# A change to a kernel

A Trainium2 kernel in raw Bass. Each change is traced through the code before it is run; then its result is given, and at the end why.

## The inputs

From the reference program:

~~~python
kernel_name = 'mk_adj_ffn_d2_adj_r2_b71f40'
~~~

The reference program's inputs, by name, type and shape:

~~~text
x: float32 [32, 256, 128]
adj: float32 [32, 256, 256]
L0_gnn_w_se: float32 [3, 128]
L0_gnn_b_se: float32 [3]
L0_gnn_conv1_w: float32 [128, 128, 1]
L0_gnn_bn1_g: float32 [128]
L0_gnn_bn1_b: float32 [128]
L0_gnn_bn1_m: float32 [128]
L0_gnn_bn1_v: float32 [128]
L0_gnn_conv2_w: float32 [128, 128, 17]
L0_gnn_bn2_g: float32 [128]
L0_gnn_bn2_b: float32 [128]
L0_gnn_bn2_m: float32 [128]
L0_gnn_bn2_v: float32 [128]
L0_gnn_w_msg: float32 [128, 128]
L0_gnn_b_msg: float32 [128]
L0_gnn_w_ih: float32 [384, 256]
L0_gnn_b_ih: float32 [384]
L0_gnn_w_hh: float32 [384, 128]
L0_gnn_b_hh: float32 [384]
L0_ffn_W_in: float32 [128, 644]
L0_ffn_conv_w: float32 [384, 4]
L0_ffn_conv_b: float32 [384]
L0_ffn_dt_bias: float32 [4]
L0_ffn_A_log: float32 [4]
L0_ffn_D: float32 [4]
L0_ffn_norm_w: float32 [256]
L0_ffn_W_out: float32 [256, 128]
L0_ffn_W_lin: float32 [128, 128]
L0_ffn_b_lin: float32 [128]
L1_gnn_weight: float32 [128, 128]
L1_gnn_bias: float32 [128]
L1_ffn_router_w: float32 [8, 128]
L1_ffn_w1: float32 [8, 341, 128]
L1_ffn_w2: float32 [8, 128, 341]
L1_ffn_w3: float32 [8, 341, 128]
~~~

## The kernel

This version passes the check below. Parts that the changes do not touch are left out, as marked.

~~~python
from contextlib import ExitStack
import concourse.bass as bass
from concourse import mybir
F32 = mybir.dt.float32
F32R = mybir.dt.float32r
ACT = mybir.ActivationFunctionType
ALU = mybir.AluOpType
AX = mybir.AxisListType
P = 128
BS = 32
N = 256
T = 4
G = 2
S = T * P
STEPS = BS * N // S
NT = STEPS * T
# ... lines 17 to 23 left out
    def live(self):
        return not isinstance(self.t, int) or 0 <= self.t < self.steps
# ... lines 26 to 34 left out
def need(eng, sem, count):
    if isinstance(count, int) and count <= 0:
        return
    eng.wait_ge(sem, count)
# ... lines 39 to 51 left out
class Phase:
# ... lines 53 to 58 left out
    def sb(self, name, shape, dt=F32):
        return self.ctx.enter_context(self.nc.sbuf_tensor(self.name + name, shape, dt))
    def pair(self, name, shape):
        return Pair(self.sb(name + "_hi", shape, F32R), self.sb(name + "_lo", shape, F32R))
    def psum(self, name, shape):
        return self.ctx.enter_context(self.nc.psum_tensor(self.name + name, shape, F32))
# ... lines 65 to 87 left out
def gnn_phase(nc, x_dram, adjT_dram, adj_dram, w, X, norm, eye):
    TAPS = 17
# ... lines 90 to 92 left out
    MS = M + EVEN - 1
# ... lines 94 to 97 left out
    with ExitStack() as ctx:
# ... lines 99 to 115 left out
        minus_half = sb("minus_half", [P, 4])
# ... lines 117 to 119 left out
        stats = sb("stats", [P, 2, T, 6])
# ... lines 121 to 126 left out
        xs = pair("xs", [P, 2, S])
# ... lines 128 to 130 left out
        hs = pair("hs", [P, G, MS])
# ... lines 132 to 178 left out
        stats_done, mv_done, veps_done, rstd_done = sem("stats_done"), sem("mv_done"), sem("veps_done"), sem("rstd_done")
# ... lines 180 to 187 left out
        dist_done, exp_done, masked, A_split = (sem(s) for s in ("dist_done", "exp_done", "masked", "A_split"))
        conv2_done, v_ready, xc_hi_f, xc_split = (sem(s) for s in ("conv2_done", "v_ready", "xc_hi_f", "xc_split"))
        nmp_done, nmp_hi, nmp_split = sem("nmp_done"), sem("nmp_hi"), sem("nmp_split")
        ghn_done, gh_ready, r_done, z_done, n_done = (sem(s) for s in ("ghn_done", "gh_ready", "r_done", "z_done", "n_done"))
        tr_ready, tz_ready, rg_ready, u_ready, tn_ready, d_ready, g_ready, hT_ready = (
            sem(s) for s in ("tr_ready", "tz_ready", "rg_ready", "u_ready", "tn_ready", "d_ready", "g_ready", "hT_ready"))
        back_done, x_updated = sem("back_done"), sem("x_updated")
# ... lines 195 to 218 left out
        def _(pool):
# ... lines 220 to 242 left out
            def body(s):
# ... lines 244 to 247 left out
                if isinstance(s.t, int) and s.t == 0:
                    pool.wait_ge(w_in[CONV2], 16)
                    taps = stages[CONV2][:].rearrange("p (k d) -> p k d", k=TAPS)
# ... lines 251 to 272 left out
        def _(act):
# ... lines 274 to 282 left out
            def body(s):
# ... lines 284 to 343 left out
                if b.live():
                    act.wait_ge(r_done, b.t + 1)
                    need(act, rg_ready, b.t)
                    act.activation(tr[:], p_r[:], ACT.Tanh, bias=scales[:, 4:5], scale=0.5).then_inc(tr_ready, 1)
                    act.wait_ge(z_done, b.t + 1)
                    need(act, g_ready, b.t)
                    act.activation(tz[:], p_z[:], ACT.Tanh, bias=scales[:, 5:6], scale=0.5).then_inc(tz_ready, 1)
                    act.wait_ge(u_ready, b.t + 1)
                    need(act, hT_ready, b.t)
                    act.activation(tn[:], n_arg[:], ACT.Tanh, bias=vecs[:, B_IH + 2:B_IH + 3]).then_inc(tn_ready, 1)
                if s.live():
                    act.wait_ge(dist_done, s.t + 1)
                    need(act, masked, s.t)
                    act.activation(E[:], p_dist[:], ACT.Exp).then_inc(exp_done, 1)
                    act.wait_ge(rows_in[s.p], 16 * (s.u + 1))
                    for j in range(T):
                        need(act, deg_done, T * s.t + j - 1)
                        act.activation(summed[:, j % 2], adj[:, s.p, j], ACT.Copy, accum_out=norm[:, 0, bass.ds(s.t * T + j, 1)]).then_inc(deg_done, 1)
            run_steps(act, body, 1)
        @block.vector
        def _(dve):
            def body(s):
# ... lines 366 to 379 left out
                if b.live():
                    dve.wait_ge(exp_done, b.t + 1)
                    dve.wait_ge(adj_in[b.p], 16 * (b.u + 1))
                    dve.tensor_tensor(Am[:], E[:], adjT[:, b.p], ALU.mult).then_inc(masked, 1)
                    dve.wait_ge(masked, b.t + 1)
# ... lines 385 to 409 left out
                if a.live():
                    dve.wait_ge(x_hi_f, 2 * (a.t + 1))
                    need(dve, n_done, a.t - 1)
                    dve.tensor_tensor(xs.lo[:, a.p], p_xT[:], xs.hi[:, a.p].bitcast(F32), ALU.subtract).then_inc(x_split, 1)
# ... lines 414 to 421 left out
                if c.live():
                    dve.wait_ge(back_done, c.t + 1)
                    xt = X[:, bass.ts(c.t, T), :].rearrange("p t d -> p (t d)")
                    dve.tensor_tensor(xt, xt, p_back, ALU.add).then_inc(x_updated, 1)
# ... lines 426 to 455 left out
                if b.live():
# ... lines 457 to 459 left out
                    if c.live():
                        dve.wait_ge(x_updated, c.t + 1)
                        need(dve, next_norm, c.t)
                    dve.scalar_tensor_tensor(out=v[:], in0=tr[:], scalar=1.0, in1=gh[:], op0=ALU.add, op1=ALU.mult).then_inc(rg_ready, 1)
                if c.live():
                    if not b.live():
                        dve.wait_ge(x_updated, c.t + 1)
                        need(dve, next_norm, c.t)
                    for j in range(T):
                        dve.bn_stats(next_stats[:, j, :], X[:, c.t * T + j, :]).then_inc(next_stats_done, 1)
# ... lines 470 to 476 left out
                if c.live():
                    if not b.live():
                        dve.wait_ge(next_stats_done, T * (c.t + 1))
                    for j in range(T):
                        dve.bn_aggr(next_mv[:, j, :], next_stats[:, j, :]).then_inc(next_mv_done, 1)
                    dve.wait_ge(next_mv_done, T * (c.t + 1))
                    dve.tensor_copy(norm[:, 1:3, bass.ds(c.t * T, T)], next_mv[:].rearrange("p t k -> p k t")).then_inc(next_norm, 1)
            run_steps(dve, body, 3)
        @block.tensor
        def _(pe):
            pe.wait_ge(eye_in, 16)
            def body(s):
# ... lines 489 to 560 left out
                if b.live():
                    pe.wait_ge(xc_split, b.t + 1)
                    pe.wait_ge(nmp_split, b.t + 1)
                    for k, (bank, done) in enumerate(((p_r, r_done), (p_z, z_done), (p_n, n_done))):
# ... lines 565 to 571 left out
HEADS = 4
HD = 64
DI = HEADS * HD
DS = 64
XBC = DI + 2 * DS
TAPS = 4
DT, NEG_CUM = 0, 1
def mamba_weights(nc, ctx, w):
    shapes = {
        "w_in": ([P, DI + XBC], w["W_in_zx"]),
        "w_outT": ([P, DI], w["W_outT"]),
# ... lines 583 to 585 left out
        "never": ([P, P], w["never"]),
        "b_lin": ([P, P], spread(w["b_lin"])),
    }
    return {name: (ctx.enter_context(nc.sbuf_tensor("m_" + name, shape, F32)), src) for name, (shape, src) in shapes.items()}
def mamba_phase(nc, w, next_weights, X, XT, table, norm, inv, cum_dram, eye):
# ... lines 591 to 597 stand in the diff
        w_in, w_outT, w_lin, vecs, D, never, b_lin = (next_weights[name][0] for name in ("w_in", "w_outT", "w_lin", "vecs", "D", "never", "b_lin"))
        w_dt = sb("w_dt", [P, SEQ_ROWS + P])
        per_row = sb("per_row", [P, 2])
        A_pos = sb("A_pos", [P, 1])
        ones_row = sb("ones_row", [P, N])
        dt_, dA, cum_ = (sb(s, [P, N]) for s in ("dt", "dA", "cum_rows"))
        w_out = sb("w_out", [P, 2, P])
        minus_half, ones, eps = sb("minus_half", [P, T]), sb("ones", [P, 1]), sb("eps", [P, 1])
        cum = sb("cum", [P, 2, HEADS, S])
        late = sb("late", [P, 2, HEADS, G, P])
        c_ = sb("c", [P, 2, 3, G, N])
        xs = sb("xs", [P, 3, 2, S])
        zs = sb("zs", [P, 3, 2, S])
        Bt, Ct = sb("Bt", [DS, 2, S]), sb("Ct", [DS, 2, S])
        xdt = sb("xdt", [P, 2, T, DI])
        dec = sb("dec", [P, G, HEADS, NB])
        W = sb("W", [P, 2, G, HEADS, NB])
        skip = sb("skip", [P, 2, P])
        y2 = sb("y2", [P, 2, 2, S])
        sq = sb("sq", [P, 2, S])
        sqs = sb("sqs", [P, S])
        ms, rs = sb("ms", [P, 2, T]), sb("rs", [P, 2, T])
        stats = sb("stats", [P, T, 6])
        xn = y2[:].rearrange("p a k s -> p (a k s)")[:, 0:3 * S].rearrange("p (b t d) -> p b t d", b=3, t=T)
        logs, rough, vr, vrr = (sqs[:, k * P:(k + 1) * P].rearrange("p (k t) -> p k t", k=2) for k in range(4))
        absu, e_, l_, u_ = (sq[:, k // 2, k % 2 * N:(k % 2 + 1) * N] for k in range(4))
        p_x = ph.psum("p_x", [P, 3, S])
        p_zY = ph.psum("p_zY", [P, 2, S])
        p_hG = ph.psum("p_hG", [P, 2, S])
# ... lines 627 to 632 stand in the diff
        p_turned = [bank.rearrange("p (c d) -> p c d", c=2) for bank in (p_hG[:, 0, 0:N], p_o[:, N:2 * N])]
        names = ("cleared rows_in next_loaded eps_ready ones_ready logs_done rough_done chain inv_ready xn_ready xT_done XT_ready dt_done A_ready "
                 "abs_ready e_ready l_ready u_ready dt_ready dA_ready cum_ready turned_done table_ready written "
                 "consts w2_done w2_ready x_done first_tap taps z_done zs_ready xs_ready B_ready C_ready xh_done xdt_ready G_done "
                 "masked first_late late_biased late_ready dec_ready W_ready Y_done y2_ready sq_ready sqs_ready ss_done ms_ready rs_ready out_done biased x_updated skip_ready stats_done mv_done")
# ... lines 638 to 647 stand in the diff
        def _(sp):
            sp.dma_start(per_row[:], w["dt_rows"]).then_inc(q["rows_in"], 16)
            sp.wait_ge(q["cleared"], 1)
            sp.dma_start(w_dt[:, SEQ_ROWS:P], w["W_dt"]).then_inc(q["rows_in"], 16)
            for dst, src in next_weights.values():
                sp.dma_start(dst[:], src).then_inc(q["next_loaded"], 16)
            sp.wait_ge(q["cum_ready"], 1)
            sp.dma_start(cum_dram.rearrange("h (j l) -> j h l", l=N), cum_[:]).then_inc(q["written"], 16)
# ... lines 656 to 662 stand in the diff
            pool.memset(eps[:], EPS).then_inc(q["eps_ready"], 1)
            pool.memset(w_dt[:], 0.0).then_inc(q["cleared"], 1)
            pool.memset(ones_row[:], 1.0).then_inc(q["ones_ready"], 1)
            pool.memset(minus_half[:], -0.5).then_inc(q["consts"], 1)
            pool.memset(ones[:], 1.0).then_inc(q["consts"], 1)
            pool.wait_ge(q["consts"], 2)
# ... lines 669 to 680 stand in the diff
                    pool.tensor_tensor(rows[:, :, :, 0], rows[:, :, :, 0], triangle, ALU.add).then_inc(q["masked"], 1)
                    if s:
                        pool.wait_ge(q["table_ready"], 4)
                        pool.tensor_tensor(late[:, s % 2], rows[:, :, :, 1], late_bias(s), ALU.add).then_inc(q["late_biased"], 1)
                        pool.wait_ge(q["late_biased"], s)
                        pool.tensor_tensor(late[:, s % 2], late[:, s % 2], triangle, ALU.add).then_inc(q["late_ready"], 1)
                    for half in range(2):
# ... lines 688 to 696 stand in the diff
            act.wait_ge(q["eps_ready"], 1)
            act.activation(logs[:], norm[:, 0:3:2], ACT.Ln, bias=eps[:, 0:1]).then_inc(q["logs_done"], 1)
            act.wait_ge(q["logs_done"], 1)
            act.activation(rough[:], logs[:], ACT.Exp, scale=-0.5).then_inc(q["rough_done"], 1)
            act.wait_ge(q["rows_in"], 16 * 2)
            act.activation(A_pos[:], per_row[:, 1:2], ACT.Exp).then_inc(q["A_ready"], 1)
            def first_taps(s):
                for k in range(3):
                    act.wait_ge(q["x_done"], 3 * s + k + 1)
                    last_tap = k * TAPS + TAPS - 1
                    act.activation(c_[:, s % 2, k], p_x[:, k].rearrange("p (g n) -> p g n", g=G), ACT.Identity, scale=vecs[:, last_tap:last_tap + 1],
                                   bias=vecs[:, 3 * TAPS + k:3 * TAPS + k + 1]).then_inc(q["first_tap"], 1)
            for s in range(STEPS):
# ... lines 710 to 712 left out
            act.activation(absu[:], p_dt, ACT.Abs, bias=per_row[:, 0:1]).then_inc(q["abs_ready"], 1)
            act.wait_ge(q["abs_ready"], 1)
            act.activation(e_[:], absu[:], ACT.Exp, scale=-1.0).then_inc(q["e_ready"], 1)
            act.wait_ge(q["e_ready"], 1)
            act.activation(l_[:], e_[:], ACT.Ln, bias=1.0).then_inc(q["l_ready"], 1)
            act.wait_ge(q["next_loaded"], 16 * len(next_weights))
            first_taps(0)
            act.wait_ge(q["w2_done"], 1)
            for k in range(2):
                act.activation(w_out[:, k, :], p_w2[:, k], ACT.Copy, scale=vecs[:, 15 + k:16 + k]).then_inc(q["w2_ready"], 1)
            pieces = table[:].rearrange("p (j c) k h -> p k c j h", c=2)
            act.wait_ge(q["turned_done"], 1)
# ... lines 725 to 771 stand in the diff
            dve.wait_ge(q["rough_done"], 1)
            dve.scalar_tensor_tensor(out=vr[:], in0=norm[:, 0:3:2], scalar=EPS, in1=rough[:], op0=ALU.add, op1=ALU.mult).then_inc(q["chain"], 1)
            dve.wait_ge(q["chain"], 1)
            dve.scalar_tensor_tensor(out=vrr[:], in0=vr[:], scalar=-0.5, in1=rough[:], op0=ALU.mult, op1=ALU.mult).then_inc(q["chain"], 1)
# ... lines 776 to 778 left out
            for s in range(STEPS):
                need(dve, q["xT_done"], s - 2)
                for j in range(T):
                    t = s * T + j
                    dve.tensor_scalar(xn[:, s % 3, j, :], X[:, t, :], norm[:, 1, t:t + 1], inv[:, 1, t:t + 1], ALU.subtract, ALU.mult).then_inc(q["xn_ready"], 1)
            def later_taps(s):
                for tap in range(TAPS - 1):
                    shift = TAPS - 1 - tap
                    for k in range(3):
                        if tap == 0:
                            dve.wait_ge(q["first_tap"], 3 * s + k + 1)
                        else:
                            dve.wait_ge(q["taps"], 9 * s + 3 * (tap - 1) + k + 1)
                        out = c_[:, s % 2, k, :, shift:]
                        x = p_x[:, k].rearrange("p (g n) -> p g n", g=G)[:, :, 0:N - shift]
                        dve.scalar_tensor_tensor(out=out, in0=x, scalar=vecs[:, k * TAPS + tap:k * TAPS + tap + 1], in1=out, op0=ALU.mult, op1=ALU.add).then_inc(q["taps"], 1)
            dve.wait_ge(q["next_loaded"], 16 * len(next_weights))
            for k in range(2):
                dve.tensor_scalar(skip[:, k], eye[:], D[:, k:k + 1], None, ALU.mult).then_inc(q["skip_ready"], 1)
# ... lines 798 to 802 left out
            dve.wait_ge(q["dt_ready"], 1)
            dve.wait_ge(q["A_ready"], 1)
            dve.tensor_scalar(dA[:], dt_[:], A_pos[:, 0:1], -1.0, ALU.mult, ALU.mult).then_inc(q["dA_ready"], 1)
            dve.wait_ge(q["dA_ready"], 1)
# ... lines 807 to 856 stand in the diff
                xT = XT[:, s * S:(s + 1) * S]
                for k in range(3):
                    pe.matmul(p_x[:, k], w_in[:, DI + k * P:DI + (k + 1) * P], xT, start=True, stop=True).then_inc(q["x_done"], 1)
            for i in range(STEPS + 1):
                s, b = i, i - 1
                if live(s):
                    pe.wait_ge(q["xn_ready"], T * (s + 1))
                    need(pe, q["XT_ready"], s - 2)
                    for j in range(T):
                        last = pe.transpose(p_xT[s % 3][:, j * P:(j + 1) * P], xn[:, s % 3, j, :], eye[:])
                    last.then_inc(q["xT_done"], 1)
                if live(b):
# ... lines 869 to 871 left out
                    for g in range(G):
                        j = b * G + g
                        last = pe.matmul(p_dt, w_dt[:, SEQ_ROWS - HEADS * j:SEQ_ROWS - HEADS * j + P], XT[:, j * N:(j + 1) * N], start=j == 0, stop=j == BS - 1)
# ... lines 875 to 881 left out
            pe.wait_ge(q["XT_ready"], STEPS)
            for k in range(2):
                last = pe.matmul(p_zY[:, k], w_in[:, k * P:(k + 1) * P], XT[:, 0:S], start=True, stop=True)
            last.then_inc(q["z_done"], 1)
            def turn(src, k):
                for c in range(2):
                    last = pe.transpose(p_turned[k][:, c], src[:, c * P:(c + 1) * P], eye[:])
                last.then_inc(q["turned_done"], 1)
# ... lines 890 to 898 stand in the diff
                    x_product(s)
                    if s == 1:
                        pe.wait_ge(q["cum_ready"], 1)
                        turn(cum_, NEG_CUM)
                    need(pe, q["zs_ready"], s)
                    need(pe, q["y2_ready"], s - 2)
                    for k in range(2):
                        last = pe.matmul(p_zY[:, k], w_in[:, k * P:(k + 1) * P], xT, start=True, stop=True)
# ... lines 907 to 959 stand in the diff
TOPK = 2
H = 341
HP = H + 1
CH = [(0, P), (P, P), (2 * P, H - 2 * P)]
PASS = NT + EX
RUN = PASS - 1
# ... lines 966 to 978 left out
def dispatch_phase(nc, w, X, norm, dinv, rows, source, words, filled, pad_at, nothing, experts, adjT_dram, sorted_dram, eye):
# ... lines 980 to 984 left out
    TG = GROUP * T
    PICK, DEST = TAKE, TAKE + 1
    KE = TOPK * EX
    END = STEPS + DEST + 1
    w1, w3, w2 = experts
    with ExitStack() as ctx:
        ph = Phase(nc, ctx, "c_")
        sb, sem = ph.sb, ph.sem
        weight, bias = sb("weight", [P, P]), sb("bias", [P, P])
        router, rev = sb("router", [P, EX]), sb("rev", [P, EX])
        before, ones = sb("before", [P, P]), sb("ones", [P, P])
# ... lines 996 to 1006 left out
        scale, shift = sb("scale", [P, 2, T]), sb("shift", [P, 2, T])
        eps = sb("eps", [P, 1])
        xs = sb("xs", [P, 2, T, P])
# ... lines 1010 to 1014 left out
        m1, m2, f1, f2, z, den, gate, e2 = (sb(s, [P, TG]) for s in ("m1", "m2", "f1", "f2", "z", "den", "gate", "e2"))
# ... lines 1016 to 1039 left out
        def live(s):
            return 0 <= s < STEPS
# ... lines 1042 to 1049 left out
        def _(sp):
            def load(i):
                sp.dma_start(adjT[:, i % ADJ], adjT_dram[i * G:(i + 1) * G].rearrange("g (a m) n -> m g a n", m=P)).then_inc(adjT_in[i % ADJ], 16)
            load(0)
            sp.dma_start(bias[:], spread(w["gcn_b"])).then_inc(q["bias_in"], 16)
# ... lines 1055 to 1078 left out
        def _(pool):
            pool.memset(ones[:], 1.0).then_inc(q["early"], 1)
            pool.memset(eps[:], EPS).then_inc(q["early"], 1)
# ... lines 1082 to 1090 left out
            for i in range(END + 1):
                for s in range(2 * i, min(2 * i + 2, STEPS)):
                    pool.wait_ge(q["xs_ready"], T * (i + 1))
                    tt = slice(s * T, (s + 1) * T)
                    pool.tensor_tensor(rows[:, tt, RES:RES + P], X[:, tt, :], bb, ALU.add).then_inc(q["biased"], 1)
# ... lines 1096 to 1112 left out
        def _(act):
            act.preload_act_table_set("natural_log_exp_and_others")
            act.wait_ge(q["early"], 2)
            act.activation(logs1[:], norm[:, 2], ACT.Ln, bias=eps[:, 0:1]).then_inc(q["logs1_done"], 1)
            act.wait_ge(q["logs1_done"], 1)
            act.activation(rough1[:], logs1[:], ACT.Exp, scale=-0.5).then_inc(q["rough1_done"], 1)
            for i in range(END):
                s, a, c, e, f = i - XS, i - AGG, i - NORM2, i - COPY2, i - TAKE
                if live(c):
                    act.wait_ge(q["mv2_done"], T * (c + 1))
                    need(act, q["rough_done"], c)
                    act.activation(logs[:], mv[:, c % 2, :, 1], ACT.Ln, bias=eps[:, 0:1]).then_inc(q["logs_done"], 1)
                    act.wait_ge(q["logs_done"], c + 1)
                    need(act, q["scale_ready"], c)
                    act.activation(rough[:], logs[:], ACT.Exp, scale=-0.5).then_inc(q["rough_done"], 1)
# ... lines 1128 to 1136 left out
                if live(s):
                    need(act, q["agg_done"], s - 1)
                    act.wait_ge(q["norm1_ready"], 2)
                    for j in range(T):
                        t = s * T + j
                        act.activation(xs[:, s % 2, j], X[:, t], ACT.Identity, bias=shift1[:, t:t + 1], scale=scale1[:, t:t + 1]).then_inc(q["xs_ready"], 1)
# ... lines 1143 to 1151 left out
                if live(c):
                    act.wait_ge(q["shift_ready"], c + 1)
                    for j in range(T):
                        t = c * T + j
                        act.activation(rows[:, t, XN:XN + P], rows[:, t, RES:RES + P], ACT.Identity, bias=shift[:, c % 2, j:j + 1], scale=scale[:, c % 2, j:j + 1]).then_inc(q["xn2_ready"], 1)
                n, half = group(i - PICK)
                if n is not None and half == GROUP - 1:
                    need(act, q["gates_ready"], 2 * n)
                    act.wait_ge(q["gaps_ready"], 2 * n + 1)
                    act.activation(ex[:], gap[:], ACT.Exp).then_inc(q["ex_ready"], 1)
                    act.wait_ge(q["gaps_ready"], 2 * n + 2)
                    act.activation(e2[:], m2[:], ACT.Exp).then_inc(q["ex_ready"], 1)
# ... lines 1164 to 1166 left out
        def _(dve):
# ... lines 1168 to 1181 left out
            dve.scalar_tensor_tensor(out=shift1[:], in0=norm[:, 1], scalar=-1.0, in1=scale1[:], op0=ALU.mult, op1=ALU.mult).then_inc(q["norm1_ready"], 1)
            for i in range(END):
                u, c = i - OUT, i - NORM2
                if live(c):
# ... lines 1186 to 1189 left out
                    dve.scalar_tensor_tensor(out=scale[:, c % 2], in0=vrr[:], scalar=1.5, in1=rough[:], op0=ALU.add, op1=ALU.mult).then_inc(q["scale_ready"], 1)
                    dve.wait_ge(q["scale_ready"], c + 1)
                    dve.scalar_tensor_tensor(out=shift[:, c % 2], in0=mv[:, c % 2, :, 0], scalar=-1.0, in1=scale[:, c % 2], op0=ALU.mult, op1=ALU.mult).then_inc(q["shift_ready"], 1)
                if live(u):
                    dve.wait_ge(q["biased"], u + 1)
                    dve.wait_ge(q["out_done"], u + 1)
# ... lines 1196 to 1201 left out
                    for j in range(T):
                        dve.wait_ge(q["updated"], u * T + j + 1)
                        dve.bn_stats(stats2[:, u % 2, j, :], rows[:, u * T + j, RES:RES + P]).then_inc(q["stats2_done"], 1)
# ... lines 1205 to 1315 left out
def expert_phase(nc, source, words, filled, pad_at, nothing, experts, sorted_dram, out_dram, eye):
# ... lines 1317 to 1320 left out
    with ExitStack() as ctx:
# ... lines 1322 to 1336 left out
        def live(t):
            return 0 <= t < TICKS and t % (RUN + DRAIN) < RUN
# ... lines 1339 to 1348 left out
        def _(sp):
            for t in filter(live, range(TICKS)):
# ... lines 1351 to 1359 left out
                if u == 0 and k:
                    real = sp.value_load(filled[0:1, 0:1], min_val=NT, max_val=RUN)
                    late = [p for p in range(XG) if sends(p, NT) < sends(p, RUN)]
# ... lines 1363 to 1461 left out
def build(nc, ins, out_dram, scratch):
    with ExitStack() as ctx:
        X = ctx.enter_context(nc.sbuf_tensor("x_tokens", [P, NT, P], F32))
        eye = ctx.enter_context(nc.sbuf_tensor("eye", [P, P], F32))
        norm = ctx.enter_context(nc.sbuf_tensor("norm", [P, 3, NT], F32))
# ... lines 1467 to 1469 left out
        with ExitStack() as table_ctx:
            XT = table_ctx.enter_context(nc.sbuf_tensor("xT_all", [P, NT * P], F32))
            table = table_ctx.enter_context(nc.sbuf_tensor("table", [P, NT, 2, HEADS], F32))
# ... lines 1473 to 1475 left out
        nothing = ctx.enter_context(nc.sbuf_tensor("nothing", [P, ROW], F32))
# ... lines 1477 to 1532 left out
    scratch = {"cum": nc.dram_tensor("cum_scratch", (HEADS, BS * N), F32, kind="Internal").ap(),
               "sorted0": nc.dram_tensor("sorted0_scratch", (ROWS, ROW), F32, kind="Internal").ap(),
               "sorted1": nc.dram_tensor("sorted1_scratch", (ROWS, ROW), F32, kind="Internal").ap()}
# ... lines 1536 to 1538 left out
~~~

## The check

Each version is built for the chip and then run in the instruction-level simulator with its race detector on. The run must end, and the outputs must be finite and agree with the reference within bounds. A version can fail by a data race, a semaphore race, a deadlock, NaN or inf, wrong values, a read of memory that it has not written, or a refusal by the build. The simulator fills memory that was never written with NaN and refuses most reads of bytes that still belong to an earlier tile. The race detector takes semaphore waits and drains, with what follows from them, as order. Queue order serves between TensorE's matmuls and transposes, except in the row-tile case below; on another engine it does not order a compute instruction's write after an earlier compute instruction's read, whatever the distance. It also counts as data races, when nothing orders them, two engines on one PSUM bank and 32-partition quadrant, reads included; two matmuls from different row tiles of one tiling mode into one bank and quadrant; and two Pool instructions in which different Q7 cores both read or both write the same 16 partitions, the cores being counted from each operand's start partition. A wait on an engine's compute instruction covers its earlier compute instructions. Most reads of SBUF or PSUM bytes last written under another tensor's name are refused, padding included.

## Change 1, to the kernel above

~~~diff
--- before.py
+++ after.py
@@ -591,7 +591,7 @@
     SILU, DEC, W_LAG, Y_LAG, GATED, OUT, UPDATE = 1, 1, 2, 2, 3, 4, 5
     NB = 3 * P
     SEQ_ROWS = P - HEADS
-    DECS = G * HEADS + 1
+    LATE = G * HEADS
     with ExitStack() as ctx:
         ph = Phase(nc, ctx, "m_")
         sb, sem = ph.sb, ph.sem
@@ -627,6 +627,9 @@
         p_o = ph.psum("p_o", [P, S])
         p_xh = p_hG[:].rearrange("p a b -> p (a b)").rearrange("p (t d) -> p t d", t=T)
         p_ss = p_zY[:, 0, 0:T]
+        p_last_o = {STEPS - 4: p_x[:, 2], STEPS - 3: p_o, STEPS - 2: p_x[:, 2], STEPS - 1: p_o}
+        p_last_ss = {STEPS - 4: p_ss, STEPS - 3: p_hG[:, 0, 0:T], STEPS - 2: p_hG[:, 1, 0:T], STEPS - 1: p_hG[:, 0, 0:T]}
+        p_last_Y = p_x[:, 0:2]
         p_xT = [p_hG[:, 0], p_hG[:, 1], p_zY[:, 0]]
         p_w2 = p_zY[:, 1, 0:2 * P].rearrange("p (k d) -> p k d", k=2)
         p_dt = p_o[:, 0:N]
@@ -638,10 +641,12 @@
         q = {s: sem(s) for s in names.split()}
         cum_in = [sem(f"cum_in{p}") for p in range(2)]
         block = ctx.enter_context(nc.Block())
-        END = STEPS + UPDATE
+        LAST = STEPS - 1
         triangle = never[:].rearrange("p (a b l) -> p a b l", a=1, b=1).broadcast_to([P, HEADS, G, P])
         def live(s):
             return 0 <= s < STEPS
+        def dec_count(s):
+            return 2 * LATE + (LATE + 1) * s
         def late_bias(s):
             return table[:, s * T + 1:s * T + T:2, NEG_CUM].rearrange("p g (h a) -> p h g a", a=1).broadcast_to([P, HEADS, G, P])
         @block.sync
@@ -656,7 +661,7 @@
             sp.wait_ge(q["next_loaded"], 16 * len(next_weights))
             sp.wait_ge(q["written"], 16)
             for s in range(STEPS):
-                need(sp, q["dec_ready"], DECS * (s - 1))
+                need(sp, q["dec_ready"], dec_count(s - 2) if s > 1 else 0)
                 sp.dma_start(cum[:, s % 2], cum_dram[:, s * S:(s + 1) * S].partition_broadcast(P)).then_inc(cum_in[s % 2], 16)
         @block.gpsimd
         def _(pool):
@@ -669,12 +674,18 @@
             pool.wait_ge(q["next_loaded"], 16 * len(next_weights))
             pool.wait_ge(q["xn_ready"], NT)
             bb = b_lin[:].rearrange("p (a d) -> p a d", a=1).broadcast_to([P, 2, P])
-            for i in range(END):
+            def half_squares(o):
+                pool.wait_ge(q["sq_ready"], o + 1)
+                need(pool, q["ss_done"], o)
+                pool.tensor_tensor(sqs[:], sq[:, 0], sq[:, 1], ALU.add).then_inc(q["sqs_ready"], 1)
+            def root(o):
+                need(pool, q["x_updated"], T * (o - 1))
+                pool.wait_ge(q["ms_ready"], o + 1)
+                pool.tensor_tensor(rs[:, o % 2], ms[:, o % 2], minus_half[:], ALU.pow).then_inc(q["rs_ready"], 1)
+            for i in range(STEPS):
                 s, o = i, i - OUT
                 if live(o):
-                    pool.wait_ge(q["sq_ready"], o + 1)
-                    need(pool, q["ss_done"], o)
-                    pool.tensor_tensor(sqs[:], sq[:, 0], sq[:, 1], ALU.add).then_inc(q["sqs_ready"], 1)
+                    half_squares(o)
                 if live(s):
                     pool.wait_ge(cum_in[s % 2], 16 * (s // 2 + 1))
                     rows = cum[:, s % 2].rearrange("p h (g b l) -> p h g b l", g=G, b=2)
@@ -688,9 +699,15 @@
                         xt = X[:, s * T + 2 * half:s * T + 2 * half + 2, :]
                         pool.tensor_tensor(xt, xt, bb, ALU.add).then_inc(q["biased"], 1)
                 if live(o):
-                    need(pool, q["x_updated"], T * (o - 1))
-                    pool.wait_ge(q["ms_ready"], o + 1)
-                    pool.tensor_tensor(rs[:, o % 2], ms[:, o % 2], minus_half[:], ALU.pow).then_inc(q["rs_ready"], 1)
+                    root(o)
+            half_squares(LAST - 3)
+            root(LAST - 3)
+            half_squares(LAST - 2)
+            root(LAST - 2)
+            half_squares(LAST - 1)
+            root(LAST - 1)
+            half_squares(LAST)
+            root(LAST)
         @block.scalar
         def _(act):
             act.preload_act_table_set("natural_log_exp_and_others")
@@ -725,47 +742,69 @@
             for c in range(2):
                 act.activation(pieces[:, DT, c], p_turned[DT][:, c].rearrange("p (j h) -> p j h", h=HEADS), ACT.Copy).then_inc(q["table_ready"], 1)
             act.preload_act_table(ACT.Silu)
-            for i in range(END):
+            def silus(d):
+                cc = c_[:, d % 2].rearrange("p k g n -> p k (g n)")
+                act.wait_ge(q["taps"], 9 * (d + 1))
+                need(act, q["Y_done"], d - 2)
+                need(act, q["xh_done"], d - 2)
+                act.activation(xs[:, d % 3], cc[:, 0:2], ACT.Silu).then_inc(q["xs_ready"], 1)
+                need(act, q["G_done"], d - 1)
+                act.activation(Bt[:, d % 2], cc[0:DS, 2], ACT.Silu).then_inc(q["B_ready"], 1)
+                act.activation(Ct[:, d % 2], cc[DS:P, 2], ACT.Silu).then_inc(q["C_ready"], 1)
+            def means(o, p_of):
+                act.wait_ge(q["ss_done"], o + 1)
+                need(act, q["rs_ready"], o - 1)
+                act.activation(ms[:, o % 2], p_of, ACT.Identity, scale=1.0 / DI, bias=eps[:, 0:1]).then_inc(q["ms_ready"], 1)
+            def decays(d):
+                act.wait_ge(q["table_ready"], 4)
+                act.wait_ge(q["masked"], d + 1)
+                need(act, q["W_ready"], 2 * d)
+                for g in range(G):
+                    for h in range(HEADS):
+                        act.activation(dec[:, g, h, 0:N], cum[:, d % 2, h, g * N:(g + 1) * N], ACT.Exp,
+                                       bias=table[:, d * T + 2 * g, NEG_CUM, h:h + 1]).then_inc(q["dec_ready"], 1)
+                if d:
+                    act.wait_ge(q["late_ready"], d)
+                    act.activation(dec[:, :, :, N:NB], late[:, d % 2].rearrange("p h g l -> p g h l"), ACT.Exp).then_inc(q["dec_ready"], 1)
+                else:
+                    act.wait_ge(q["first_late"], 1)
+                    for g in range(G):
+                        for h in range(HEADS):
+                            act.activation(dec[:, g, h, N:NB], late[:, 0, h, g], ACT.Exp,
+                                           bias=table[:, 2 * g + 1, NEG_CUM, h:h + 1]).then_inc(q["dec_ready"], 1)
+            def squares(y):
+                need(act, q["sqs_ready"], y)
+                act.wait_ge(q["y2_ready"], y + 1)
+                act.activation(sq[:], y2[:, y % 2], ACT.Square).then_inc(q["sq_ready"], 1)
+            for i in range(STEPS):
                 s, d, y, o = i, i - DEC, i - GATED, i - OUT
                 if live(d):
-                    cc = c_[:, d % 2].rearrange("p k g n -> p k (g n)")
-                    act.wait_ge(q["taps"], 9 * (d + 1))
-                    need(act, q["Y_done"], d - 2)
-                    need(act, q["xh_done"], d - 2)
-                    act.activation(xs[:, d % 3], cc[:, 0:2], ACT.Silu).then_inc(q["xs_ready"], 1)
-                    need(act, q["G_done"], d - 1)
-                    act.activation(Bt[:, d % 2], cc[0:DS, 2], ACT.Silu).then_inc(q["B_ready"], 1)
-                    act.activation(Ct[:, d % 2], cc[DS:P, 2], ACT.Silu).then_inc(q["C_ready"], 1)
-                if live(s):
-                    need(act, q["C_ready"], s - 1)
-                    if s:
-                        first_taps(s)
-                    act.wait_ge(q["z_done"], s + 1)
-                    need(act, q["y2_ready"], s - 2)
-                    act.activation(zs[:, s % 3], p_zY[:], ACT.Silu).then_inc(q["zs_ready"], 1)
+                    silus(d)
+                need(act, q["C_ready"], s - 1)
+                if s:
+                    first_taps(s)
+                act.wait_ge(q["z_done"], s + 1)
+                need(act, q["y2_ready"], s - 2)
+                act.activation(zs[:, s % 3], p_zY[:], ACT.Silu).then_inc(q["zs_ready"], 1)
                 if live(o):
-                    act.wait_ge(q["ss_done"], o + 1)
-                    need(act, q["rs_ready"], o - 1)
-                    act.activation(ms[:, o % 2], p_ss, ACT.Identity, scale=1.0 / DI, bias=eps[:, 0:1]).then_inc(q["ms_ready"], 1)
+                    means(o, p_ss)
                 if d == 0:
                     act.wait_ge(q["turned_done"], 2)
                     for c in range(2):
                         act.activation(pieces[:, NEG_CUM, c], p_turned[NEG_CUM][:, c].rearrange("p (j h) -> p j h", h=HEADS), ACT.Copy, scale=-1.0).then_inc(q["table_ready"], 1)
                 if live(d):
-                    act.wait_ge(q["table_ready"], 4)
-                    act.wait_ge(q["masked"], d + 1)
-                    need(act, q["W_ready"], 2 * d)
-                    for g in range(G):
-                        for h in range(HEADS):
-                            act.activation(dec[:, g, h, 0:N], cum[:, d % 2, h, g * N:(g + 1) * N], ACT.Exp,
-                                           bias=table[:, d * T + 2 * g, NEG_CUM, h:h + 1]).then_inc(q["dec_ready"], 1)
-                    act.wait_ge(q["first_late"], 2)
-                    need(act, q["late_ready"], d)
-                    act.activation(dec[:, :, :, N:NB], late[:, d % 2].rearrange("p h g l -> p g h l"), ACT.Exp).then_inc(q["dec_ready"], 1)
+                    decays(d)
                 if live(y):
-                    need(act, q["sqs_ready"], y)
-                    act.wait_ge(q["y2_ready"], y + 1)
-                    act.activation(sq[:], y2[:, y % 2], ACT.Square).then_inc(q["sq_ready"], 1)
+                    squares(y)
+            silus(LAST)
+            means(LAST - 3, p_last_ss[LAST - 3])
+            decays(LAST)
+            squares(LAST - 2)
+            means(LAST - 2, p_last_ss[LAST - 2])
+            squares(LAST - 1)
+            means(LAST - 1, p_last_ss[LAST - 1])
+            squares(LAST)
+            means(LAST, p_last_ss[LAST])
         @block.vector
         def _(dve):
             dve.wait_ge(q["eps_ready"], 1)
@@ -807,50 +846,66 @@
             dve.wait_ge(q["ones_ready"], 1)
             dve.tensor_tensor_scan(out=cum_[:], data0=ones_row[:], data1=dA[:], initial=0.0, op0=ALU.mult, op1=ALU.add).then_inc(q["cum_ready"], 1)
             later_taps(0)
-            for i in range(END):
+            def gate(y, p_from):
+                dve.wait_ge(q["Y_done"], y + 1)
+                dve.wait_ge(q["zs_ready"], y + 1)
+                need(dve, q["out_done"], y - 1)
+                need(dve, q["sq_ready"], y - 1)
+                dve.tensor_tensor(y2[:, y % 2], p_from, zs[:, y % 3], ALU.mult).then_inc(q["y2_ready"], 1)
+            def scan_matrix(v):
+                dve.wait_ge(q["dec_ready"], dec_count(v))
+                dve.wait_ge(q["G_done"], v + 1)
+                need(dve, q["Y_done"], v - 1)
+                for g in range(G):
+                    gm = p_hG[:, g, 0:NB].rearrange("p (a n) -> p a n", a=1).broadcast_to([P, HEADS, NB])
+                    dve.tensor_tensor(W[:, v % 2, g], dec[:, g], gm, ALU.mult).then_inc(q["W_ready"], 1)
+            def scaled_x(d):
+                dve.wait_ge(q["table_ready"], 2)
+                dve.wait_ge(q["xh_done"], d + 1)
+                need(dve, q["Y_done"], d - 1)
+                dt = table[:, d * T:(d + 1) * T, DT].rearrange("p t (h a) -> p t h a", a=1).broadcast_to([P, T, HEADS, HD])
+                dve.tensor_tensor(xdt[:, d % 2].rearrange("p t (h e) -> p t h e", h=HEADS), p_xh.rearrange("p t (h e) -> p t h e", h=HEADS), dt, ALU.mult).then_inc(q["xdt_ready"], 1)
+            def update(u, p_from):
+                dve.wait_ge(q["rs_ready"], u + 1)
+                dve.wait_ge(q["biased"], 2 * (u + 1))
+                dve.wait_ge(q["out_done"], u + 1)
+                for j in range(T):
+                    xt = X[:, u * T + j, :]
+                    dve.scalar_tensor_tensor(out=xt, in0=p_from[:, j * P:(j + 1) * P], scalar=rs[:, u % 2, j:j + 1], in1=xt,
+                                             op0=ALU.mult, op1=ALU.add).then_inc(q["x_updated"], 1)
+                for j in range(T):
+                    dve.wait_ge(q["x_updated"], u * T + j + 1)
+                    dve.bn_stats(stats[:, j], X[:, u * T + j, :]).then_inc(q["stats_done"], 1)
+                for j in range(T):
+                    dve.wait_ge(q["stats_done"], u * T + j + 1)
+                    dve.bn_aggr(norm[:, 1:3, u * T + j], stats[:, j]).then_inc(q["mv_done"], 1)
+            for i in range(STEPS):
                 s, d, v, y, u = i, i - DEC, i - W_LAG, i - GATED, i - UPDATE
                 if live(y):
-                    dve.wait_ge(q["Y_done"], y + 1)
-                    dve.wait_ge(q["zs_ready"], y + 1)
-                    need(dve, q["out_done"], y - 1)
-                    need(dve, q["sq_ready"], y - 1)
-                    dve.tensor_tensor(y2[:, y % 2], p_zY[:], zs[:, y % 3], ALU.mult).then_inc(q["y2_ready"], 1)
+                    gate(y, p_zY[:])
                 if live(v):
-                    dve.wait_ge(q["dec_ready"], DECS * (v + 1))
-                    dve.wait_ge(q["G_done"], v + 1)
-                    need(dve, q["Y_done"], v - 1)
-                    for g in range(G):
-                        gm = p_hG[:, g, 0:NB].rearrange("p (a n) -> p a n", a=1).broadcast_to([P, HEADS, NB])
-                        dve.tensor_tensor(W[:, v % 2, g], dec[:, g], gm, ALU.mult).then_inc(q["W_ready"], 1)
+                    scan_matrix(v)
                 if live(u):
-                    dve.wait_ge(q["rs_ready"], u + 1)
-                    dve.wait_ge(q["biased"], 2 * (u + 1))
-                    dve.wait_ge(q["out_done"], u + 1)
-                    for j in range(T):
-                        xt = X[:, u * T + j, :]
-                        dve.scalar_tensor_tensor(out=xt, in0=p_o[:, j * P:(j + 1) * P], scalar=rs[:, u % 2, j:j + 1], in1=xt,
-                                                 op0=ALU.mult, op1=ALU.add).then_inc(q["x_updated"], 1)
-                    for j in range(T):
-                        dve.wait_ge(q["x_updated"], u * T + j + 1)
-                        dve.bn_stats(stats[:, j], X[:, u * T + j, :]).then_inc(q["stats_done"], 1)
-                    for j in range(T):
-                        dve.wait_ge(q["stats_done"], u * T + j + 1)
-                        dve.bn_aggr(norm[:, 1:3, u * T + j], stats[:, j]).then_inc(q["mv_done"], 1)
-                if live(s) and s:
+                    update(u, p_o)
+                if s:
                     later_taps(s)
                 if live(d):
-                    dve.wait_ge(q["table_ready"], 2)
-                    dve.wait_ge(q["xh_done"], d + 1)
-                    need(dve, q["Y_done"], d - 1)
-                    dt = table[:, d * T:(d + 1) * T, DT].rearrange("p t (h a) -> p t h a", a=1).broadcast_to([P, T, HEADS, HD])
-                    dve.tensor_tensor(xdt[:, d % 2].rearrange("p t (h e) -> p t h e", h=HEADS), p_xh.rearrange("p t (h e) -> p t h e", h=HEADS), dt, ALU.mult).then_inc(q["xdt_ready"], 1)
+                    scaled_x(d)
                 if d == 0:
                     dve.wait_ge(cum_in[0], 16)
                     rows = cum[:, 0].rearrange("p h (g b l) -> p h g b l", g=G, b=2)
                     dve.tensor_tensor(late[:, 0], rows[:, :, :, 1], triangle, ALU.add).then_inc(q["first_late"], 1)
-                    dve.wait_ge(q["first_late"], 1)
-                    dve.wait_ge(q["table_ready"], 4)
-                    dve.tensor_tensor(late[:, 0], late[:, 0], late_bias(0), ALU.add).then_inc(q["first_late"], 1)
+            gate(LAST - 2, p_zY[:])
+            scan_matrix(LAST - 1)
+            update(LAST - 4, p_o)
+            scaled_x(LAST)
+            scan_matrix(LAST)
+            gate(LAST - 1, p_zY[:])
+            update(LAST - 3, p_last_o[LAST - 3])
+            update(LAST - 2, p_last_o[LAST - 2])
+            gate(LAST, p_last_Y)
+            update(LAST - 1, p_last_o[LAST - 1])
+            update(LAST, p_last_o[LAST])
         @block.tensor
         def _(pe):
             def x_product(s):
@@ -890,9 +945,50 @@
             pe.wait_ge(q["dt_ready"], 1)
             turn(dt_, DT)
             pe.wait_ge(q["consts"], 2)
-            for i in range(END):
+            def gated_product(o, p_to):
+                pe.wait_ge(q["y2_ready"], o + 1)
+                for j in range(T):
+                    for k in range(2):
+                        last = pe.matmul(p_to[:, j * P:(j + 1) * P], y2[:, o % 2, k, j * P:(j + 1) * P], w_out[:, k, :], start=k == 0, stop=k == 1)
+                last.then_inc(q["out_done"], 1)
+            def square_sums(o, p_to):
+                pe.wait_ge(q["sqs_ready"], o + 1)
+                for j in range(T):
+                    last = pe.matmul(p_to[:, j:j + 1], sqs[:, j * P:(j + 1) * P], ones[:], start=True, stop=True)
+                last.then_inc(q["ss_done"], 1)
+            def turned_x(d):
+                need(pe, q["W_ready"], 2 * d)
+                pe.wait_ge(q["xs_ready"], d + 1)
+                for j in range(T):
+                    for k in range(2):
+                        last = pe.transpose(p_xh[:, j, k * P:(k + 1) * P], xs[:, d % 3, k, j * P:(j + 1) * P], eye[:])
+                last.then_inc(q["xh_done"], 1)
+            def scan(v, p_to):
+                pe.wait_ge(q["W_ready"], 2 * (v + 1))
+                pe.wait_ge(q["xdt_ready"], v + 1)
+                pe.wait_ge(q["xs_ready"], v + 1)
+                pe.wait_ge(q["skip_ready"], 2)
+                for g in range(G):
+                    for h in range(HEADS):
+                        k, p0 = h // 2, h % 2 * HD
+                        hs = slice(h * HD, (h + 1) * HD)
+                        l0 = g * N
+                        pe.matmul(p_to[p0:p0 + HD, k, l0:l0 + N], skip[:, k, p0:p0 + HD], xs[:, v % 3, k, l0:l0 + N], start=True, stop=False)
+                        pe.matmul(p_to[p0:p0 + HD, k, l0:l0 + N], xdt[:, v % 2, 2 * g, hs], W[:, v % 2, g, h, 0:N], start=False, stop=False)
+                        last = pe.matmul(p_to[p0:p0 + HD, k, l0 + P:l0 + N], xdt[:, v % 2, 2 * g + 1, hs], W[:, v % 2, g, h, N:NB], start=False, stop=True)
+                last.then_inc(q["Y_done"], 1)
+            def state_product(d):
+                pe.wait_ge(q["xdt_ready"], d + 1)
+                pe.wait_ge(q["B_ready"], d + 1)
+                pe.wait_ge(q["C_ready"], d + 1)
+                for g in range(G):
+                    l0 = g * N
+                    pe.matmul(p_hG[:, g, 0:N], Bt[:, d % 2, l0:l0 + P], Ct[:, d % 2, l0:l0 + N], start=True, stop=True)
+                    last = pe.matmul(p_hG[:, g, N:NB], Bt[:, d % 2, l0 + P:l0 + N], Ct[:, d % 2, l0 + P:l0 + N], start=True, stop=True)
+                last.then_inc(q["G_done"], 1)
+            for i in range(STEPS):
                 s, d, v, o = i, i - DEC, i - Y_LAG, i - OUT
-                if live(s) and s:
+                if s:
                     xT = XT[:, s * S:(s + 1) * S]
                     need(pe, q["taps"], 9 * s)
                     need(pe, q["first_tap"], 3 * s)
@@ -907,53 +1003,41 @@
                     last.then_inc(q["z_done"], 1)
                 if live(o):
                     need(pe, q["x_updated"], T * o)
-                    pe.wait_ge(q["y2_ready"], o + 1)
-                    for j in range(T):
-                        for k in range(2):
-                            last = pe.matmul(p_o[:, j * P:(j + 1) * P], y2[:, o % 2, k, j * P:(j + 1) * P], w_out[:, k, :], start=k == 0, stop=k == 1)
-                    last.then_inc(q["out_done"], 1)
-                    pe.wait_ge(q["zs_ready"], min(s + 1, STEPS))
-                    need(pe, q["y2_ready"], min(s - 2, STEPS))
-                    pe.wait_ge(q["sqs_ready"], o + 1)
-                    for j in range(T):
-                        last = pe.matmul(p_ss[:, j:j + 1], sqs[:, j * P:(j + 1) * P], ones[:], start=True, stop=True)
-                    last.then_inc(q["ss_done"], 1)
+                    gated_product(o, p_o)
+                    pe.wait_ge(q["zs_ready"], s + 1)
+                    square_sums(o, p_ss)
                 if live(d):
                     if d == 0:
                         pe.wait_ge(q["table_ready"], 2)
-                    need(pe, q["W_ready"], 2 * d)
-                    pe.wait_ge(q["xs_ready"], d + 1)
-                    for j in range(T):
-                        for k in range(2):
-                            last = pe.transpose(p_xh[:, j, k * P:(k + 1) * P], xs[:, d % 3, k, j * P:(j + 1) * P], eye[:])
-                    last.then_inc(q["xh_done"], 1)
+                    turned_x(d)
                 if live(v):
-                    pe.wait_ge(q["zs_ready"], min(s + 1, STEPS))
+                    pe.wait_ge(q["zs_ready"], s + 1)
                     need(pe, q["y2_ready"], v)
                     if live(o):
                         pe.wait_ge(q["ms_ready"], o + 1)
-                    pe.wait_ge(q["W_ready"], 2 * (v + 1))
-                    pe.wait_ge(q["xdt_ready"], v + 1)
-                    pe.wait_ge(q["xs_ready"], v + 1)
-                    pe.wait_ge(q["skip_ready"], 2)
-                    for g in range(G):
-                        for h in range(HEADS):
-                            k, p0 = h // 2, h % 2 * HD
-                            hs = slice(h * HD, (h + 1) * HD)
-                            l0 = g * N
-                            pe.matmul(p_zY[p0:p0 + HD, k, l0:l0 + N], skip[:, k, p0:p0 + HD], xs[:, v % 3, k, l0:l0 + N], start=True, stop=False)
-                            pe.matmul(p_zY[p0:p0 + HD, k, l0:l0 + N], xdt[:, v % 2, 2 * g, hs], W[:, v % 2, g, h, 0:N], start=False, stop=False)
-                            last = pe.matmul(p_zY[p0:p0 + HD, k, l0 + P:l0 + N], xdt[:, v % 2, 2 * g + 1, hs], W[:, v % 2, g, h, N:NB], start=False, stop=True)
-                    last.then_inc(q["Y_done"], 1)
+                    scan(v, p_zY)
                 if live(d):
-                    pe.wait_ge(q["xdt_ready"], d + 1)
-                    pe.wait_ge(q["B_ready"], d + 1)
-                    pe.wait_ge(q["C_ready"], d + 1)
-                    for g in range(G):
-                        l0 = g * N
-                        pe.matmul(p_hG[:, g, 0:N], Bt[:, d % 2, l0:l0 + P], Ct[:, d % 2, l0:l0 + N], start=True, stop=True)
-                        last = pe.matmul(p_hG[:, g, N:NB], Bt[:, d % 2, l0 + P:l0 + N], Ct[:, d % 2, l0 + P:l0 + N], start=True, stop=True)
-                    last.then_inc(q["G_done"], 1)
+                    state_product(d)
+            pe.wait_ge(q["taps"], 9 * STEPS)
+            gated_product(LAST - 3, p_last_o[LAST - 3])
+            square_sums(LAST - 3, p_last_ss[LAST - 3])
+            turned_x(LAST)
+            pe.wait_ge(q["x_updated"], T * (LAST - 3))
+            gated_product(LAST - 2, p_last_o[LAST - 2])
+            state_product(LAST)
+            pe.wait_ge(q["y2_ready"], LAST - 1)
+            pe.wait_ge(q["ms_ready"], LAST - 2)
+            scan(LAST - 1, p_zY)
+            pe.wait_ge(q["W_ready"], 2 * STEPS)
+            square_sums(LAST - 2, p_last_ss[LAST - 2])
+            scan(LAST, p_last_Y)
+            pe.wait_ge(q["x_updated"], T * (LAST - 2))
+            gated_product(LAST - 1, p_last_o[LAST - 1])
+            square_sums(LAST - 1, p_last_ss[LAST - 1])
+            pe.wait_ge(q["x_updated"], T * (LAST - 1))
+            gated_product(LAST, p_last_o[LAST])
+            pe.wait_ge(q["ms_ready"], LAST - 1)
+            square_sums(LAST, p_last_ss[LAST])
 BF16 = mybir.dt.bfloat16
 I32 = mybir.dt.int32
 EX = 8
~~~

### Trace

1. The diff in order.
   - Constants: `DECS` goes and `LATE = 8` comes.
   - New views: `p_last_o`, `p_last_ss` and `p_last_Y` over the banks of `p_x`, `p_hG`, `p_zY` and `p_o`.
   - `END` goes; `LAST = 15` and `dec_count` come.
   - SP: new threshold on `dec_ready` before `cum[:, s % 2]` is reloaded.
   - Pool: helpers `half_squares` and `root`, loop cut to 16 trips, tail for 12..15.
   - ACT: helpers, step-0 late decays now take the bias from `table`, tail.
   - DVE: helpers, the second `first_late` add goes, tail.
   - PE: helpers, the wait `need(pe, q["y2_ready"], min(s - 2, STEPS))` goes, tail using the new banks.

2. `dec_ready` counts. ACT's `decays(0)` gives 8 for `0:N` and 8 for `N:NB`, 16 in all. Each later step gives 8 + 1 = 9. `dec_count(v)` = 16 + 9v: 16 for v=0, 25 for v=1, 151 for v=15. Both the DVE wait and the SP wait use it. SP at s=2 waits for 16 and at s=15 for dec_count(13) = 133, the last read of that slot. The counts agree.

3. Late decays of step 0. DVE writes `late[:, 0]` = rows + triangle and raises `first_late` to 1, which ACT waits for. The old bias was `table[:, 1:4:2, NEG_CUM]`, so group g used index 2g+1; the new bias is `table[:, 2 * g + 1, NEG_CUM, h:h + 1]`, a [P, 1] scalar. `table_ready` 4 is waited for first. Output and input are both [P, 128]. Does Pool overwrite `late[:, 0]` at s=2 too soon? It waits for `cum_in[0]` at 32, whose DMA follows `dec_ready` 16, so all those reads are over.

4. Coverage of the tails, with loops over i = 0..15.
   - Pool reaches o=11, and its tail does 12..15.
   - ACT reaches silus/decays 14, squares 12 and means 11; its tail does silus and decays 15, squares 13..15 and means 12..15.
   - DVE reaches gate 12, scan_matrix 13, update 10 and scaled_x 14; its tail supplies gate 13..15, scan_matrix 14, 15, update 11..15 and scaled_x 15.
   - PE reaches scan 13, turned_x and state_product 14 and o=11; its tail supplies the rest.
   
   Nothing is missing or doubled.

5. Does a cycle arise in the tail? PE's `state_product(15)` follows `x_updated` 48, which `update(11)` gives before DVE's `scaled_x(15)`. DVE's `scan_matrix(15)` needs `G_done` 16 and ACT's `decays(15)`, which follows `means(12)` and hence `ss_done` 13, issued early by PE. `gate(14)` needs `Y_done` 15 from `scan(14)`. `update(13)` needs `rs_ready` 14, through `squares(13)`, `sqs_ready` 14 and `square_sums(13)`. `gate(15)` needs `scan(15)`, issued before the waits of `gated_product(14)`. Every wait has its producer ahead; no cycle.

6. `p_x` reused. PE waits for `taps` 144, meaning that `later_taps(15)` is complete; those taps follow `first_tap` 48, so ACT's reads are over too. `gated_product(12)` into `p_x[:, 2]` and later `scan(15)` into `p_x[:, 0:2]` meet no old reader. `gated_product(14)` into `p_x[:, 2]` waits for `x_updated` 52, the end of `update(12)`. `p_o` for 13 waits for 48 and for 15 waits for 56. These close.

7. The first use of `p_last_ss`: step 12 goes to `p_ss`, which is `p_zY[:, 0, 0:4]`. What does that bank hold? At i=15 PE runs `scan(13, p_zY)`, then `state_product(14)`. The tail is then:
   - `pe.wait_ge(q["taps"], 9 * STEPS)`;
   - `gated_product(12)`, waiting for `y2_ready` 13;
   - `square_sums(12)`, waiting for `sqs_ready` 13, writing `p_zY[:, 0, 0:4]` with `start=True`.
   
   Y of step 13 is read by DVE's `gate(LAST - 2, p_zY[:])`, which raises `y2_ready` to 14. The open question is whether any wait of PE implies 14.

8. Each path into that matmul:
   - `taps` 144 comes from `later_taps(15)` in DVE's trip i=15, before `gate(13)` in program order.
   - `xdt_ready` 15, waited for in `state_product(14)`, comes from `scaled_x(14)`, also before `gate(13)`.
   - `y2_ready` 13 is `gate(12)`.
   - `sqs_ready` 13 is Pool's `half_squares(12)`, which follows `sq_ready` 13 and `ss_done` 12; `squares(12)` on ACT waits only for `y2_ready` 13. ACT's earlier work at i=15 needs `W_ready` 28 (`scan_matrix(13)`), `z_done` 16 and `y2_ready` 13.
   - Pool's `root(11)` needs `x_updated` 40 and `ms_ready` 12. Its s=15 work needs `cum_in[1]`, whose reload needs dec_count(13).
   
   None reaches `gate(13)`. The first later PE wait that does is `W_ready` 30 in `turned_x(15)`, given by `scan_matrix(14)` after `gate(13)`, and it follows `square_sums(12)`.

9. Is the opposite order given, the read after the write? `gate(13)` waits for `Y_done` 14, `zs_ready` 14, `out_done` 12 and `sq_ready` 12. None depends on `ss_done` 13. The DVE read and the PE write are unordered both ways, on the same bytes and the same bank over all quadrants. The Trainium skill's page "PSUM — Partial Sum Buffer" says a TensorE write and a VectorE read in one bank and quadrant must be held apart by a semaphore.

10. Comparison with the removed lines: old trip i=16 had s=16, o=12, and `need(pe, q["y2_ready"], min(s - 2, STEPS))` waited for 14, exactly `gate(13)`, before the sums. Inside the new loop the loss is harmless: at s=15 the z product already waits for `y2_ready` 13, covering `gate(12)`. The tail has no z product, so that cover ends there.

11. The remaining `p_last_ss` uses. Steps 13 and 14 go to `p_hG` banks 0 and 1 after `W_ready` 32, when `scan_matrix(15)` has finished reading. Step 15 goes to bank 0 after `ms_ready` 14, the end of `means(13)`. `scan(14, p_zY)` waits for `y2_ready` 14 and `ms_ready` 13. These close, and show that 14 is waited for only after the exposed matmul.

12. Weighing: counts, late bias, coverage and cycle check hold. The one fault is `square_sums(12)` into `p_zY` beside `gate(13)`. The ordering is absent on every schedule, so the race detector should meet it; altered Y values in four columns could also follow, but only if the write lands first. The forecast is a data race, a PSUM bank conflict included.

Verdict before the run: it fails with a data race (chance of passing: 4 in 100).

### Result

The version failed with a data race.

~~~text
PsumBankConflict: PSUM bank conflict (core 0): PE WRITE(m_p_zY) and the earlier DVE READ(m_p_zY) both use PSUM bank 3, partitions 0-31, and nothing orders them: the earlier instruction is DVE instruction #1070 and engine PE is only synchronized with DVE instructions through #1069.
Prior Instruction I-4234 : DVE TensorTensor wait:S[m_sq_ready]>=12 out=[dt.float32@m_y2_set+1024:[[2048, 128], [1, 1024]]] in=[dt.float32@m_p_zY_set:[[1024, 128], [1, 1024]], dt.float32@m_zs_set+1024:[[3072, 128], [1, 1024]]] op=AluOpType.mult  update:S[m_y2_ready]++1
Current Instruction I-5556 :  PE Matmult wait:S[m_sqs_ready]>=13 out=[dt.float32@m_p_zY_set:[[1024, 128], [1, 1]]] in=[dt.float32@m_ones_set:[[1, 128], [1, 1]], dt.float32@m_sqs_set:[[512, 128], [1, 128]]] start_tensor_calc=True stop_tensor_calc=True tile_size=(128, 128) tile_position=(0, 0) 
~~~

## Trying a fix

Steps 7 to 10 found this fault. PE I-5556, waiting for `m_sqs_ready` 13, is `square_sums(12)`; DVE I-4234, #1070, waiting for `m_sq_ready` 12, is `gate(13)`. PE is synchronized only through #1069, so bank 3 of `p_zY` needs a wait for `y2_ready` 14 before the sums.

~~~diff
--- before.py
+++ after.py
@@ -1021,4 +1021,5 @@
             pe.wait_ge(q["taps"], 9 * STEPS)
             gated_product(LAST - 3, p_last_o[LAST - 3])
+            pe.wait_ge(q["y2_ready"], LAST - 1)
             square_sums(LAST - 3, p_last_ss[LAST - 3])
             turned_x(LAST)
~~~

`LAST - 1` is 14, the count that `gate(13)` gives after its read of `p_zY`. The new risk is a cycle: `gate(13)` needs `Y_done` 14, `zs_ready` 14, `out_done` 12 and `sq_ready` 12, and DVE's earlier `scaled_x(14)` needs `xh_done` 15. All come from work issued before the new wait or independent of it. The other tail banks are held apart by printed waits, so a hidden second fault is possible but unlikely. Chance of passing: 92 in 100.

The patched version passed the check.

The pass confirms that PE's wait for `y2_ready` 14 removes the conflict and brings no deadlock in the simulator; the patched version was not run on a chip. This cures the fault: the read of `gate(13)` now comes before the write. It gives up the overlap of `square_sums(12)` with `gate(13)` and keeps the rest of the change. The printed later wait for the same count is now redundant.

## Why change 1 failed

The rule that decides the case is that two engines on one PSUM bank and quadrant need an order, reads included; the check and the Trainium skill's page "PSUM — Partial Sum Buffer" both have it. Before the change the removed `need(pe, q["y2_ready"], min(s - 2, STEPS))` stood in front of these sums. By that page a chip does not arbitrate: an overlap raises `PSUM_COLLISION` and can spoil the read.

The trace in hindsight. Step 8 decided it, and steps 9 and 10 complete it with the missing reverse order and the removed wait.

Two steps contain false words. Step 8 says `squares(12)` "waits only for `y2_ready` 13"; the code also has `need(act, q["sqs_ready"], y)`, which is 12, and this does not reach `gate(13)` either. Step 12 says that altered values follow "only if the write lands first"; by the PSUM page an overlapping read mostly returns wrong data as well.

The patched version keeps the counts, late bias and tail banks that steps 2 to 6 and 11 judged sound, and the check found no fault in them.

To carry over. When a pipelined loop's last trips are unrolled and a guarded wait is dropped, compute the count that wait reached in each drained trip and name the reads that it covered. Check that in the tail that wait, or another order after the same reads, stands before the first write into a PSUM bank that they use.
